# A change to a kernel

A Trainium2 kernel in Tile. Each change is traced through the code before it is run; then its result is given, and at the end why.

## The inputs

The reference program's inputs, by name, type and shape:

~~~text
x: float32 [2, 256, 256]
ctx_1024: float32 [2, 4096, 256]
mask_BxS2_bk0: bool [2, 4096]
mask_BxS2_ik0: int32 [2, 4096]
L0_xattn_Wq: float32 [256, 256]
L0_xattn_bq: float32 [256]
L0_xattn_Wk: float32 [256, 256]
L0_xattn_bk: float32 [256]
L0_xattn_Wv: float32 [256, 256]
L0_xattn_bv: float32 [256]
L0_xattn_Wo: float32 [256, 256]
L0_xattn_bo: float32 [256]
L0_attn_scale1: float32 [256]
L0_attn_scale2: float32 [256]
L0_attn_gamma: float32 [256]
L0_attn_qkv_w: float32 [768, 256]
L0_attn_proj_w: float32 [256, 256]
L0_attn_proj_b: float32 [256]
L0_attn_conv1_w: float32 [512, 256]
L0_attn_conv1_b: float32 [512]
L0_attn_conv2_w: float32 [256, 512]
L0_attn_conv2_b: float32 [256]
L0_ffn_w1_w: float32 [1024, 256]
L0_ffn_w1_s: float32 [1024]
L0_ffn_w2_w: float32 [1024, 256]
L0_ffn_w2_s: float32 [1024]
L0_ffn_h1_w: float32 [1024, 1024]
L0_ffn_h1_s: float32 [1024]
L0_ffn_h2_w: float32 [1024, 1024]
L0_ffn_h2_s: float32 [1024]
L0_ffn_w3_w: float32 [256, 1024]
L0_ffn_w3_s: float32 [256]
L1_xattn_Wq: float32 [256, 256]
L1_xattn_bq: float32 [256]
L1_xattn_Wk: float32 [256, 256]
L1_xattn_bk: float32 [256]
L1_xattn_Wv: float32 [256, 256]
L1_xattn_bv: float32 [256]
L1_attn_Wq: float32 [256, 256]
L1_attn_Wk: float32 [256, 256]
L1_attn_Wv: float32 [256, 256]
L1_attn_gamma: float32 [1]
L1_ffn_gate_w: float32 [8, 256]
L1_ffn_w_gate: float32 [8, 128, 256]
L1_ffn_w_up: float32 [8, 128, 256]
L1_ffn_w_down: float32 [8, 256, 128]
L2_xattn_Wq: float32 [256, 256]
L2_xattn_bq: float32 [256]
L2_xattn_Wk: float32 [256, 256]
L2_xattn_bk: float32 [256]
L2_xattn_Wv: float32 [256, 256]
L2_xattn_bv: float32 [256]
L2_attn_W_k: float32 [256, 256]
L2_attn_W_v: float32 [256, 256]
L2_attn_W_o: float32 [256, 256]
L2_ffn_router_w: float32 [256, 8]
L2_ffn_router_b: float32 [8]
L2_ffn_routed_w1: float32 [8, 256, 128]
L2_ffn_routed_w3: float32 [8, 256, 128]
L2_ffn_routed_w2: float32 [8, 128, 256]
L2_ffn_shared_w1: float32 [2, 256, 128]
L2_ffn_shared_w3: float32 [2, 256, 128]
L2_ffn_shared_w2: float32 [2, 128, 256]
L3_xattn_q_w: float32 [256, 256]
L3_xattn_q_b: float32 [256]
L3_xattn_k_w: float32 [256, 256]
L3_xattn_k_b: float32 [256]
L3_xattn_v_w: float32 [256, 256]
L3_xattn_v_b: float32 [256]
L3_attn_Wq: float32 [256, 256]
L3_attn_Wk: float32 [256, 256]
L3_attn_Wv: float32 [512, 256]
L3_attn_Wg: float32 [512, 256]
L3_attn_Wo: float32 [256, 512]
L3_attn_gnorm_w: float32 [128]
L3_ffn_wq: float32 [256, 256]
L3_ffn_bq: float32 [256]
L3_ffn_wk: float32 [256, 256]
L3_ffn_bk: float32 [256]
L3_ffn_wv: float32 [256, 256]
L3_ffn_bv: float32 [256]
L3_ffn_wo: float32 [256, 256]
L3_ffn_bo: float32 [256]
L3_ffn_ln1_g: float32 [256]
L3_ffn_ln1_b: float32 [256]
L3_ffn_ln2_g: float32 [256]
L3_ffn_ln2_b: float32 [256]
L3_ffn_wr: float32 [256, 8]
L3_ffn_w1: float32 [8, 256, 1024]
L3_ffn_b1: float32 [8, 1024]
L3_ffn_w2: float32 [8, 1024, 256]
L3_ffn_b2: float32 [8, 256]
~~~

## The kernel

This version passes the check below. Parts that the changes do not touch are left out, as marked.

~~~python
# ... lines 1 to 4 stand in the diff
import concourse.tile as tile
from concourse import mybir
from concourse.bass_utils import run_bass_kernel_spmd
F32 = mybir.dt.float32
F32R = mybir.dt.float32r
BF16 = mybir.dt.bfloat16
U8 = mybir.dt.uint8
I32 = mybir.dt.int32
AF = mybir.ActivationFunctionType
ALU = mybir.AluOpType
AX = mybir.AxisListType
PSUM = bass.MemoryType.PSUM
DRAM = bass.MemoryType.DRAM
P = 128
B, S, D, L = 2, 256, 256, 4096
NTOK = B * S
NT = NTOK // P
QT = S // P
HEADS, HD = 16, 16
# ... lines 24 to 29 left out
STACK = 6 * HD
# ... lines 31 to 123 left out
    for i, parts in enumerate(SLOTS):
        at = 0
        for name, r, n, _ in parts:
# ... lines 127 to 176 left out
    eye = np.eye(P, dtype=np.float32)
    tri = (p[:, None] <= p[None, :]).astype(np.float32)
    diag = (p[:, None] // HD == p[None, :] // HD).astype(np.float32)
    slot = np.broadcast_to(p.astype(np.float32), (P, P))
    first = np.broadcast_to(8.0 - np.arange(8, dtype=np.float32), (P, 8))
    half = np.where(p[:, None, None] // HD + 8 * np.arange(2)[None, :, None] == np.arange(HEADS)[None, None, :], -0.5, 0.0)
# ... lines 183 to 201 left out
    at, places = 0, {}
# ... lines 203 to 206 left out
COL_AT, NCOL = _places([(n, k) for n, k, _ in COLS])
ROW_AT, NROW = _places([(n, k) for n, k, _ in ROWS])
CONST_AT, NCONST = _places([(n, c.shape[1]) for n, c in _consts()])
def host_arrays(a):
    w = np.zeros((len(SLOTS), P, SLOT), np.float32)
    for i, parts in enumerate(SLOTS):
        at = 0
        for _, r, n, layout in parts:
            w[i, :, at : at + r * n] = layout(a).reshape(P, r * n)
            at += r * n
    cols = np.zeros((P, NCOL), np.float32)
# ... lines 218 to 220 left out
    ctx = a["ctx_1024"].reshape(B * L, D)
    return {
# ... lines 223 to 227 left out
        "w": w,
        "cols": cols,
# ... lines 230 to 235 stand in the diff
    def __getitem__(self, k):
        return Pair(self.h[k], self.l[k])
    def rearrange(self, *a, **k):
        return Pair(self.h.rearrange(*a, **k), self.l.rearrange(*a, **k))
    def to_broadcast(self, shape):
        return Pair(self.h.to_broadcast(shape), self.l.to_broadcast(shape))
class Weight:
    def __init__(self, k, name):
        self.k, self.name = k, name
        self.slot, self.at, self.r, self.n = PART_AT[name]
        self.got = {}
    def __call__(self, c, lo=0, hi=None):
        a, b = c * self.n + lo, c * self.n + (self.n if hi is None else hi)
        i = a // 512
        assert (b - 1) // 512 == i
        if i not in self.got:
            self.got[i] = self.k.load_weight(self.slot, self.at + i * 512)
        return self.got[i][:, a - i * 512 : b - i * 512]
# ... lines 254 to 267 stand in the diff
    def __init__(self, ctx, tc, ins, out):
        self.tc, self.nc, self.ins, self.out = tc, tc.nc, ins, out
        self.n = 0
        pool = lambda name, **k: ctx.enter_context(tc.tile_pool(name=name, **k))
        self.pools = {c: pool(c, bufs=n) for c, (_, n) in CLASSES.items()}
        self.fix = pool("fix", bufs=1)
# ... lines 274 to 280 stand in the diff
    def t(self, pool, shape, tag, dt=F32, **k):
        self.n += 1
        return pool.tile(shape, dt, tag=tag, name=f"{tag}_{self.n}", **k)
    def tile(self, cls, shape, dt=F32):
        assert int(np.prod(shape[1:])) * SIZE[dt] <= CLASSES[cls][0], (cls, shape)
        return self.t(self.pools[cls], shape, cls, dt)
    def small(self, shape, tag, dt=F32, **k):
        return self.t(self.sm, shape, tag, dt, **k)
    def pair(self, cls, n=512):
        t = self.tile(cls, [P, 2, n], F32R)
        return Pair(t[:, 0, :], t[:, 1, :])
    def psum(self, cls="mm"):
        return self.t(self.ps[cls], [P, 512], cls)
    def psum2(self, cls="mm"):
        return self.psum(cls).rearrange("p (t d) -> p t d", t=2)
    def weight(self, name):
        if name not in self.wts:
            self.wts[name] = Weight(self, name)
        return self.wts[name]
    def load_weight(self, slot, at):
        raw = self.tile("raw", [P, 512])
# ... lines 302 to 306 left out
        at = COL_AT[name][0] + i
        return self.cols[:, at : at + n]
    def col_pair(self, name, i=0, n=1):
        at = COL_AT[name][0] + i
        return self.colp[:, at : at + n]
    def row(self, name, at=0, n=None):
        a, size = ROW_AT[name]
        n = n or size
        r = self.tile("t2", [P, n]) if n > 256 else self.t(self.rowp, [P, n], "row")
        load = self.nc.sync.dma_start(r, self.ins["rows"][0:1, a + at : a + at + n].to_broadcast([P, n]))
# ... lines 317 to 323 left out
        load = self.nc.sync.dma_start(c, self.ins["consts"][:, a + at : a + at + n])
# ... lines 325 to 327 left out
    def after(self, inst, gate=None):
        gate = gate or self.gate
        self.tc.add_manual_dep(inst.ins, gate.ins.name, mybir.DependencyInfo(mybir.DependencyClass.Sync, mybir.DependencyReason.DATA), reason="not before its stage")
    def copy(self, out, in_):
        self.flip ^= 1
        if self.flip:
            self.nc.vector.tensor_copy(out, in_)
        else:
            self.nc.scalar.copy(out, in_)
    def split(self, dst, src, low=None):
        self.nc.scalar.copy(dst.h, src)
        (low or self.nc.gpsimd).tensor_tensor(dst.l, src, f32(dst.h), ALU.subtract)
    def split_v(self, dst, src):
        self.nc.vector.tensor_copy(dst.h, src)
        self.nc.gpsimd.tensor_tensor(dst.l, src, f32(dst.h), ALU.subtract)
    def split_ps(self, dst, ps, bias=None, scale=None):
        nc = self.nc
        if bias is not None:
            nc.scalar.activation(dst.h, ps, AF.Identity, bias=bias)
            nc.vector.scalar_tensor_tensor(dst.l, ps, bias, f32(dst.h), ALU.add, ALU.subtract)
        elif scale is not None:
            nc.scalar.activation(dst.h, ps, AF.Identity, scale=scale)
            nc.vector.scalar_tensor_tensor(dst.l, ps, scale, f32(dst.h), ALU.mult, ALU.subtract)
# ... lines 351 to 358 stand in the diff
    def chain(self, ps, terms):
        for i, (a, b) in enumerate(terms):
            self.mm3(ps, a, b, i == 0, i == len(terms) - 1)
    def proj_t(self, ps, w, xT, m):
        self.chain(ps, [(w(c, m * P, (m + 1) * P), x) for c, x in enumerate(xT)])
    def proj(self, ps, xT, t, w, lo=0, hi=None):
        self.chain(ps, [(x[:, t * P : (t + 1) * P], w(c, lo, hi)) for c, x in enumerate(xT)])
    def proj_both(self, xT, w):
        ps = self.psum2()
        for t in range(QT):
            self.proj(ps[:, t, :], xT, t, w)
        return ps
# ... lines 371 to 383 left out
        xn = self.tile("t2", [P, QT, D])
# ... lines 385 to 402 left out
                u = self.tile("t2", [P, 2, S])
# ... lines 404 to 413 left out
    def proj_t_all(self, w, xT, bias=None, scale=None):
        out = self.pair("t4").rearrange("p (c n) -> p c n", c=2)
        ps = self.psum2()
# ... lines 417 to 429 left out
        xb = self.tile("t2", [P, QT, D])
        self.nc.gpsimd.tensor_tensor(xb, x, self.both(row), ALU.add)
        return xb
    def context_t(self, at):
        out = []
        for c in range(2):
            raw = self.tile("raw", [P, 512])
            self.nc.sync.dma_start(raw, self.ins["ctxT"][c * P : (c + 1) * P, at : at + 512])
            out.append(self.pair("ctx"))
            self.split(out[c], raw)
        return out
    def x_queries(self, b, pre, scale):
        nc = self.nc
        xnT = self.normed_t(self.x[b])
        qT = self.proj_t_all(self.weight(f"{pre}.wq"), xnT, bias=f"{pre}.bq")
        qk = self.proj_t_all(self.weight(f"{pre}.wk"), qT, scale=scale)
        ps = self.psum()
        self.chain(ps[0:1, :S], [(self.col_pair(f"{pre}.bk", c), qT[c]) for c in range(2)])
        qrow = self.tile("t2", [1, S])
        nc.vector.tensor_scalar(qrow, ps[0:1, :S], scale, None, ALU.mult)
        ps = self.psum()
# ... lines 451 to 455 left out
    def x_scores(self, b, queries, masked=False):
# ... lines 457 to 460 left out
        for k in range(8):
            at = b * L + k * 512
            cT = self.context_t(at)
            if masked:
# ... lines 465 to 475 stand in the diff
                    nc.vector.reduce_max(mx[:, q, k : k + 1], part, axis=AX.X)
                else:
                    nc.vector.tensor_scalar(part, ps, qb[:, q : q + 1], LEAST, ALU.add, ALU.max, accum_out=mx[:, q, k : k + 1])
        return s, mx
    def x_exp(self, scores):
        nc = self.nc
# ... lines 482 to 517 stand in the diff
        for t in range(QT):
            self.nc.vector.scalar_tensor_tensor(y[:, t, :], ps[:, t, :], ri[:, t : t + 1], xb[:, t, :], ALU.mult, ALU.add)
        self.x[b] = y
    def x_plain_out(self, b, pre, oT, ri):
        xb = self.add_row(self.x[b], self.row(f"{pre}.bv"))
        self.scaled_plus(b, self.proj_both(oT, self.weight(f"{pre}.wv")), ri, xb)
    def x0_bias(self):
        ps = self.psum()
# ... lines 526 to 530 left out
        xb = self.add_row(self.x[b], self.bo)
        cT = self.proj_t_all(self.weight("x0.wv"), oT)
# ... lines 533 to 536 left out
        xr = self.tile("t2", [P, QT, D])
# ... lines 538 to 543 left out
        return self.transposed(self.tiles(xr), scale=scale)
    def a0(self, b):
        nc = self.nc
        wq, wkv, proj = (self.weight(f"a0.{n}") for n in ("q", "kv", "proj"))
# ... lines 548 to 552 left out
        ps = self.psum2()
        for m in range(2):
            self.proj_t(ps[:, m, :], wq, xrT, m)
        sq = self.tile("t2", [P, 2, S])
        nc.scalar.activation(sq, ps, AF.Square)
        qT = self.tile("t2", [P, 2, S])
        nc.scalar.activation(qT, sq, AF.Exp, scale=-0.5)
        kx = self.tile("t2", [P, QT, D])
        v = self.tile("t2", [P, QT, 2, P])
# ... lines 562 to 564 left out
            sq = self.tile("t2", [P, 256])
# ... lines 566 to 568 left out
        kv = self.tile("t2", [P, 2, 256])
# ... lines 570 to 579 left out
        o = self.tile("t2", [P, QT, D])
# ... lines 581 to 594 left out
        oT = self.transposed(self.tiles(o))
        ps = self.proj_both(oT, proj)
        y = self.tile("t2", [P, QT, D])
        u = self.tile("t2", [P, QT, D])
# ... lines 599 to 602 left out
        hT = []
# ... lines 604 to 608 left out
            g = self.tile("t2", [P, S])
# ... lines 610 to 612 left out
        base = self.tile("t2", [P, QT, D])
        nc.gpsimd.tensor_tensor(base, x, y, ALU.add)
        ps = self.proj_both(hT, conv2)
        u = self.tile("t2", [P, QT, D])
# ... lines 617 to 620 left out
    def f0_in(self, b, h):
        nc = self.nc
        w1, w2 = self.weight("f0.w1"), self.weight("f0.w2")
        xnT = self.normed_t(self.x[b])
        for m in range(8):
# ... lines 626 to 628 left out
            g = self.tile("t2", [P, 2, S])
            nc.scalar.activation(g[:, 0, :], ps[:, 0, :], AF.Silu, scale=self.col("f0.w1", m))
            nc.vector.scalar_tensor_tensor(g[:, 1, :], ps[:, 1, :], self.col("f0.w2", m), g[:, 0, :], ALU.mult, ALU.mult)
# ... lines 632 to 638 stand in the diff
            w = self.weight(f"f0.{name}.{i}")
            pss = [self.psum() for m in range(2)]
            for c in range(8):
                for m in range(2):
                    self.mm3(pss[m], w(c, m * P, (m + 1) * P), h[c], c == 0, c == 7)
# ... lines 644 to 650 stand in the diff
    def f0_out(self, b, h):
        nc = self.nc
        ps = self.proj_both([x[:, b * S : (b + 1) * S] for x in h], self.weight("f0.w3"))
        u = self.tile("t2", [P, QT, D])
# ... lines 655 to 658 left out
    def a1(self, b):
# ... lines 660 to 662 left out
        xnT = self.transposed(self.tiles(xn))
# ... lines 664 to 667 left out
        base = self.tile("t2", [P, QT, D])
        nc.gpsimd.tensor_tensor(base, self.x[b], xn, ALU.add)
        ps = self.psum2()
        for t in range(QT):
            self.chain(ps[:, t, :], [(gT[c][:, t * P : (t + 1) * P], fT[c]) for c in range(2)])
        nm = self.small([P, QT], "nm2")
        nc.vector.tensor_reduce(nm, ps, axis=AX.X, op=ALU.max, negate=True)
        p = self.tile("t2", [P, QT, S])
        su = self.small([P, QT], "su2")
# ... lines 677 to 680 left out
        pT = self.transposed(self.tiles(p))
        ps = self.psum2()
# ... lines 683 to 685 left out
        u = self.tile("t2", [P, QT, D])
# ... lines 687 to 690 left out
    def logits(self, xT, gate, bias=None):
        nc = self.nc
        ps = self.psum()
        self.chain(ps[:8, :S], [(self.col_pair(gate, 8 * c, 8), xT[c]) for c in range(2)])
        lgT = self.tile("t2", [8, S])
        nc.scalar.copy(lgT, ps[:8, :S])
        ps = self.psum()[:, : QT * 8].rearrange("p (t e) -> p t e", t=QT)
# ... lines 698 to 711 left out
        nc.vector.reduce_max(mx, v, axis=AX.X)
        at = self.small([P, n, 8], "fm_at")
# ... lines 714 to 716 left out
        nc.vector.reduce_max(most, at, axis=AX.X)
# ... lines 718 to 728 left out
        xnT = self.normed_t(self.x[b])
# ... lines 730 to 737 left out
        wg, wu = self.weight("f1.wg"), self.weight("f1.wu")
        hs = [self.tile("big", [P, 8 * P]) for t in range(QT)]
# ... lines 740 to 744 left out
                g = self.tile("t2", [P, 512])
# ... lines 746 to 752 left out
        ps = self.psum2()
# ... lines 754 to 761 left out
    def thirds(self, parts, v, tmp):
        nc = self.nc
        nc.scalar.copy(parts[0], v)
        nc.vector.tensor_tensor(tmp, v, parts[0], ALU.subtract)
# ... lines 766 to 772 stand in the diff
        return dst
    def stack(self, rows, cls):
        halves = [self.tile(cls, [rows, HEADS // 2, S], BF16) for i in range(2)]
        for x in halves:
            self.after(self.nc.gpsimd.memset(x[STACK:rows, :, :], 1.0))
        return halves
    def fill(self, halves, src, order):
        for n, x in enumerate(halves):
            for i, c in enumerate(order):
                part = src[c, n * P : (n + 1) * P, :].rearrange("(h r) t -> r h t", r=HD)
# ... lines 783 to 786 left out
    def mh_queries(self, w, xT, bias, tag, cls):
        nc = self.nc
        ps = self.psum2()
        q = self.tile("t2", [P, 2, S])
        for m in range(2):
            self.proj_t(ps[:, m, :], w, xT, m)
            nc.vector.tensor_scalar(q[:, m, :], ps[:, m, :], self.col(bias, m), 0.25, ALU.add, ALU.mult)
        src = self.parts_out(q, tag)
        qs = self.stack(STACK + 4, cls)
        for x in qs:
# ... lines 797 to 823 stand in the diff
        nc.vector.tensor_tensor(tmp, nm, parts[:, 0, :], ALU.subtract)
        nc.vector.tensor_copy(parts[:, 1, :], tmp)
        nc.vector.tensor_tensor(parts[:, 2, :], tmp, parts[:, 1, :], ALU.subtract)
        for jj in range(2):
            ps = self.psum("tp")
            for i in range(4):
# ... lines 830 to 839 stand in the diff
            p = self.tile(cls, [P, 4, S])
            for hp in range(2):
                ps = self.psum2()
# ... lines 843 to 849 stand in the diff
                    lhsT=v(k, j),
                    rhs=p[:, j, :],
# ... lines 852 to 862 stand in the diff
        ri = self.small([P, QT, 4], "mh_ri")
        nc.vector.reciprocal(ri, ps4[:, :, :, HD])
        nc.vector.tensor_mul(
            o[:, :, g * 64 : (g + 1) * 64].rearrange("p t (j d) -> p t j d", j=4),
            ps4[:, :, :, :HD],
            ri.unsqueeze(3).to_broadcast([P, QT, 4, HD]),
        )
    def a2_merged(self):
        nc = self.nc
        wk, wv = self.weight("a2.wkT"), self.weight("a2.wv")
        u = self.tile("t2", [P, 2, P])
# ... lines 874 to 879 left out
    def a2(self, b):
        nc = self.nc
        wk, wo = self.weight("a2.wkT"), self.weight("a2.wo")
        rows = STACK + 6
        xnT = self.normed_t(self.x[b])
        ps = self.psum2()
        for m in range(2):
            self.proj_t(ps[:, m, :], wk, xnT, m)
        q = self.tile("t2", [P, 2, S])
        nc.vector.tensor_copy(q, ps)
        sq = self.tile("t2", [P, 2, S])
        nc.scalar.activation(sq, ps, AF.Square)
        src = self.parts_out(q, f"qd2{b}")
        ps = self.psum()
        for m in range(2):
# ... lines 895 to 901 stand in the diff
        ks, qs = self.stack(rows, "big"), self.stack(rows, "big")
        self.fill(ks, src, KEY_PARTS)
        self.fill(qs, src, QUERY_PARTS)
# ... lines 905 to 907 left out
        v = self.tile("t2", [P, QT, HEADS, HD + 1])
        self.after(nc.gpsimd.memset(v[:, :, :, HD], 1.0))
        ps = self.proj_both(xnT, wk)
        for t in range(QT):
            self.copy(v[:, t, :, :HD], ps[:, t, :].rearrange("p (h d) -> p h d", d=HD))
        o = self.tile("t2", [P, QT, D])
# ... lines 914 to 920 stand in the diff
        for c in range(2):
            self.mm3(ps[:, c, :], self.bd[:, c, :], oT[c])
        self.split_ps(mT, ps)
# ... lines 924 to 926 left out
    def f2_gates(self, b):
        nc = self.nc
        xnT = self.normed_t(self.x[b])
# ... lines 930 to 942 left out
        h2 = self.small([P, QT, 8], "gh")
# ... lines 944 to 949 left out
        hs = [self.tile("big", [P, 8 * P]) for t in range(QT)]
        shared = self.tile("t2", [P, QT, 2 * P])
# ... lines 952 to 956 left out
                g = self.tile("t2", [P, 512])
# ... lines 958 to 964 left out
            g = self.tile("t2", [P, 256])
# ... lines 966 to 968 left out
    def f2_down(self, b, hs, shared):
        w2, s2 = self.weight("f2.w2"), self.weight("f2.s2")
        hT = self.transposed(hs, 8, "big") + self.transposed(self.tiles(shared), 2, "big")
        self.down(b, hT, [w2(e) for e in range(8)] + [s2(e) for e in range(2)])
    def kv_setup(self):
# ... lines 974 to 980 stand in the diff
        nc.gpsimd.memset(mf, 1.0)
# ... lines 982 to 1062 stand in the diff
        turn = self.const("turn", self.tile("t2", [P, 2 * S])).rearrange("p (i n) -> p i n", i=2)
        qT = self.tile("t2", [P, 2, S])
        kT = self.tile("t4", [P, 2, 2, S])
        self.after(nc.gpsimd.memset(kT[64:, 0, :, :], 0.0))
        self.after(nc.gpsimd.memset(kT[:64, 1, :, :], 0.0))
        for i, n in enumerate("qk"):
# ... lines 1069 to 1075 stand in the diff
            if i == 0:
                nc.gpsimd.tensor_tensor(qT, u, w, ALU.add)
# ... lines 1078 to 1094 stand in the diff
            c = h // 2
            ps = self.psum2()
            for t in range(QT):
                nc.tensor.matmul(ps[:, t, :], lhsT=kT[:, h % 2, c, t * P : (t + 1) * P], rhs=qT[:, c, :], start=True, stop=True)
            aT.append(self.tile("t2", [P, 2, S]))
            nc.vector.tensor_mul(aT[h], ps, decay)
        for t in range(QT):
# ... lines 1102 to 1105 left out
            sq = self.tile("t2", [P, 4, P])
# ... lines 1107 to 1112 left out
            u = self.tile("t2", [P, 4, P])
            nc.vector.tensor_mul(u, ps, rs.unsqueeze(2).to_broadcast([P, 4, P]))
# ... lines 1115 to 1136 stand in the diff
        self.after(nc.gpsimd.memset(v[:, :, :, HD], 1.0))
        ps = self.proj_both(hT, wv)
        for t in range(QT):
            nc.vector.tensor_add(v[:, t, :, :HD], ps[:, t, :].rearrange("p (h d) -> p h d", d=HD), bv)
        o = self.tile("t2", [P, QT, D])
# ... lines 1142 to 1151 stand in the diff
        nc.vector.tensor_add(y, self.proj_both(oT, wo), xb)
        base = self.new_x(b)
        nc.gpsimd.tensor_tensor(base, self.x[b], y, ALU.add)
        h2 = self.layernorm(y)
        nc.vector.tensor_mul(h2, h2, self.both(self.row("f3.g2")))
        nc.gpsimd.tensor_tensor(h2, h2, self.both(self.row("f3.c2")), ALU.add)
        return h2, base
    def moe(self, h2s, base):
# ... lines 1160 to 1162 left out
        for b in range(B):
            hT = self.transposed(self.tiles(h2s[b]))
# ... lines 1165 to 1167 left out
        nc.vector.reduce_max(mx, lg, axis=AX.X)
# ... lines 1169 to 1171 left out
        su = sm("r_su", 1)
        nc.vector.reduce_sum(su, pr, axis=AX.X)
# ... lines 1174 to 1176 left out
        _, hot1 = self.first_max(pr, "a")
        _, hot2 = self.first_max(self.without(lg, hot1), "b")
        nc.vector.tensor_copy(m[:, :, :8], hot1)
        nc.vector.tensor_copy(m[:, :, 8:], hot2)
        ps = self.psum()
# ... lines 1182 to 1204 left out
        gate, gk = sm("r_gate"), sm("r_gk")
# ... lines 1206 to 1212 left out
        self.gate = nc.vector.tensor_scalar(place, place, -1.0, None, ALU.add)
# ... lines 1214 to 1218 left out
        pm = []
        gT = [self.pair("big") for e in range(8)]
        for i in range(NT):
            pm.append(self.tile("ctx", [P, 8, cap], F32R))
            gm = self.tile("t4", [P, 8, cap])
# ... lines 1224 to 1232 left out
        for half in range(2):
# ... lines 1234 to 1243 left out
        for e in range(8):
# ... lines 1245 to 1251 left out
                h = self.tile("t2", [P, 512])
# ... lines 1253 to 1260 left out
            ps = self.psum("acc")
            self.chain(ps[:, :D], [(hT[f], w2(f)) for f in range(8)])
            u = self.tile("t2", [P, D])
# ... lines 1264 to 1270 stand in the diff
        for b in range(B):
            ps = self.psum2()
# ... lines 1273 to 1275 left out
            o = self.tile("t2", [P, QT, D])
# ... lines 1277 to 1280 left out
        self.eye = self.const("eye")
# ... lines 1282 to 1286 left out
        self.cols = self.t(self.fix, [P, NCOL], "cols")
# ... lines 1288 to 1299 left out
        self.ones = one.to_broadcast([P, P])
        self.first, self.diag = self.const("first"), self.const("diag")
        self.half = self.const("half").rearrange("p (m h) -> p m h", m=2)
# ... lines 1303 to 1307 left out
    def x_layer(self, pre, scale, masked, out, then, between=None):
# ... lines 1309 to 1311 left out
        for b in range(B):
            e, ri = self.x_exp(s[b])
            oT = self.x_values(b, e)
# ... lines 1315 to 1317 left out
    def run(self):
        self.setup()
        self.kv_setup()
        self.x_layer("x0", 1.0 / 16.0, True, self.x0_out_first, self.a0)
        self.a0(1)
# ... lines 1323 to 1331 stand in the diff
        self.a1(1)
        g = [self.f1_gates(b) for b in range(B)]
# ... lines 1334 to 1351 stand in the diff
            self.x0_bias()
        self.x0_out(b, oT, ri)
def kernel(**inputs):
    arrays = host_arrays({k: np.asarray(v) for k, v in inputs.items()})
    nc = bacc.Bacc("TRN2", target_bir_lowering=False, num_devices=1)
    ins = {n: nc.dram_tensor(f"in_{n}", a.shape, mybir.dt.from_np(a.dtype), kind="ExternalInput").ap() for n, a in arrays.items()}
# ... lines 1358 to 1362 left out
~~~

## The check

Each version is built for the chip and then run in the instruction-level simulator with its race detector on. The run must end, and the outputs must be finite and agree with the reference within bounds. A version can fail by a data race, a semaphore race, a deadlock, NaN or inf, wrong values, a read of memory that it has not written, or a refusal by the build. The simulator fills memory that was never written with NaN and refuses most reads of bytes that still belong to an earlier tile. Tile gives a tile its slot at its first write; tiles of one tag take their slots in the order in which the code first writes them, while other ready work may be reordered; a deadlock over slots is found when the kernel is built. The race detector takes semaphore waits and drains, with what follows from them, as order. Queue order serves between TensorE's matmuls and transposes, except in the row-tile case below; on another engine it does not order a compute instruction's write after an earlier compute instruction's read, whatever the distance. It also counts as data races, when nothing orders them, two engines on one PSUM bank and 32-partition quadrant, reads included; two matmuls from different row tiles of one tiling mode into one bank and quadrant; and two Pool instructions in which different Q7 cores both read or both write the same 16 partitions, the cores being counted from each operand's start partition. A wait on an engine's compute instruction covers its earlier compute instructions. Most reads of SBUF or PSUM bytes last written under another tensor's name are refused, padding included.

## Change 1, to the kernel above

~~~diff
--- before.py
+++ after.py
@@ -1,4 +1,5 @@
 from contextlib import ExitStack
+from functools import partial
 import numpy as np
 import concourse.bacc as bacc
 import concourse.bass as bass
@@ -230,6 +231,9 @@
         "rows": np.concatenate([a[key].reshape(-1) for _, _, key in ROWS])[None, :],
         "consts": np.ascontiguousarray(np.concatenate([c for _, c in _consts()], axis=1)),
     }
+def run(steps):
+    for _ in steps:
+        pass
 class Pair:
     def __init__(self, h, l):
         self.h, self.l = h, l
@@ -254,14 +258,15 @@
 def f32(ap):
     return ap.bitcast(F32)
 CLASSES = {
-    "big": (4096, 16),
+    "big": (4096, 12),
     "ctx": (4096, 4),
-    "t4": (4096, 6),
+    "t4": (4096, 5),
     "pt": (4096, 2),
-    "w": (4096, 10),
+    "w": (4096, 11),
     "t2": (2176, 9),
-    "raw": (2048, 4),
-    "kp": (4352, 1),
+    "raw": (2048, 3),
+    "fill": (4096, 4),
+    "fv": (2176, 3),
 }
 SIZE = {F32: 4, F32R: 4, BF16: 2, U8: 1, I32: 4}
 class Perceiver:
@@ -274,7 +279,7 @@
         self.xp = pool("x", bufs=2)
         self.rowp = pool("row", bufs=3)
         self.sm = pool("small", bufs=2)
-        self.ps = {c: pool(f"ps_{c}", bufs=n, space=PSUM) for c, n in (("mm", 4), ("tp", 2), ("acc", 2))}
+        self.ps = {c: pool(f"ps_{c}", bufs=n, space=PSUM) for c, n in (("mm", 4), ("tp", 2), ("acc", 1), ("fill", 1))}
         self.dram = pool("dram", bufs=1, space=DRAM)
         self.flip, self.gate = 0, None
         self.wts = {}
@@ -351,8 +356,8 @@
         else:
             nc.scalar.copy(dst.h, ps)
             nc.vector.tensor_tensor(dst.l, ps, f32(dst.h), ALU.subtract)
-    def mm3(self, ps, a, b, start=True, stop=True):
-        mm = self.nc.tensor.matmul
+    def mm3(self, ps, a, b, start=True, stop=True, shared=False):
+        mm = partial(self.nc.tensor.matmul, skip_group_check=shared)
         mm(ps, lhsT=a.h, rhs=b.h, start=start, stop=False)
         mm(ps, lhsT=a.h, rhs=b.l, start=False, stop=False)
         mm(ps, lhsT=a.l, rhs=b.h, start=False, stop=stop)
@@ -465,11 +470,12 @@
                 gone = self.tile("t2", [P, 512], U8)
                 nc.sync.dma_start(gone, self.ins["keep"][b : b + 1, k * 512 : (k + 1) * 512].to_broadcast([P, 512]))
                 nc.vector.tensor_scalar(gone, gone, 0.0, None, ALU.is_equal)
-            s.append(self.tile("big", [P, QT, 512]))
+            if k % 2 == 0:
+                s.append([self.tile("big", [P, 2, 512]) for q in range(QT)])
             for q in range(QT):
                 ps = self.psum()
                 self.chain(ps, [(qk[c][:, q * P : (q + 1) * P], cT[c]) for c in range(2)])
-                part = s[k][:, q, :]
+                part = s[k // 2][q][:, k % 2, :]
                 if masked:
                     nc.scalar.activation(part, ps, AF.Identity, bias=qb[:, q : q + 1])
                     nc.vector.copy_predicated(part, gone, self.neg.to_broadcast([P, 512]))
@@ -482,36 +488,35 @@
         s, mx = scores
         nm = self.small([P, QT], "nm")
         nc.vector.tensor_reduce(nm, mx, axis=AX.X, op=ALU.max, negate=True)
-        su = self.small([P, QT, 8], "su")
-        for k in range(8):
+        su = self.small([P, QT, 4], "su")
+        for k in range(4):
             for q in range(QT):
-                nc.scalar.activation(s[k][:, q, :], s[k][:, q, :], AF.Exp, bias=nm[:, q : q + 1], accum_out=su[:, q, k : k + 1])
+                nc.scalar.activation(s[k][q], s[k][q], AF.Exp, bias=nm[:, q : q + 1], accum_out=su[:, q, k : k + 1])
         ri = self.small([P, QT], "ri")
         nc.vector.reduce_sum(ri, su, axis=AX.X)
         nc.vector.reciprocal(ri, ri)
         return s, ri
     def x_values(self, b, s):
         nc = self.nc
-        acc = [self.psum("acc")[:, :S] for c in range(2)]
+        acc = self.psum2("acc")
         for k in range(0, L // P, 2):
             at = b * L + k * P
             raw = self.tile("raw", [P, 2, D])
             nc.sync.dma_start(raw, self.ins["ctx"][at : at + 2 * P, :].rearrange("(k p) d -> p k d", p=P))
             cx = self.pair("ctx").rearrange("p (k d) -> p k d", k=2)
-            self.split(cx, raw)
+            self.split_v(cx, raw)
             ps = self.psum2("tp")
             for kk in range(2):
                 at = (k + kk) % 4 * P
                 for q in range(QT):
-                    nc.tensor.transpose(ps[:, kk, q * P : (q + 1) * P], s[k // 4][:, q, at : at + P], self.eye)
+                    nc.tensor.transpose(ps[:, kk, q * P : (q + 1) * P], s[k // 8][q][:, k // 4 % 2, at : at + P], self.eye)
             pT = self.pair("pt").rearrange("p (k n) -> p k n", k=2)
             self.split_ps(pT, ps)
             for kk in range(2):
                 for c in range(2):
-                    self.mm3(acc[c], cx[:, kk, c * P : (c + 1) * P], pT[:, kk, :], k + kk == 0, k + kk == L // P - 1)
+                    self.mm3(acc[:, c, :], cx[:, kk, c * P : (c + 1) * P], pT[:, kk, :], k + kk + c == 0, k + kk == L // P - 1, shared=True)
         oT = self.pair("t4").rearrange("p (c n) -> p c n", c=2)
-        for c in range(2):
-            self.split_ps(oT[:, c, :], acc[c])
+        self.split_ps(oT, acc)
         return [oT[:, 0, :], oT[:, 1, :]]
     def scaled_plus(self, b, ps, ri, xb):
         y = self.new_x(b)
@@ -632,7 +637,7 @@
             if len(h) == m:
                 h.append(self.pair("big"))
             self.split_v(h[m][:, b * S : (b + 1) * S], g[:, 1, :])
-    def f0_mid(self, h, name):
+    def f0_mid(self, h, name, classes):
         nc = self.nc
         out = []
         for i in range(4):
@@ -644,7 +649,7 @@
             for m in range(2):
                 g = self.tile("t2", [P, NTOK])
                 nc.scalar.activation(g, pss[m], AF.Gelu, scale=self.col(f"f0.{name}", 2 * i + m))
-                out.append(self.pair("big"))
+                out.append(self.pair(classes[len(out) // 4]))
                 nc.vector.tensor_copy(out[-1].h, g)
                 nc.vector.tensor_tensor(out[-1].l, g, f32(out[-1].h), ALU.subtract)
         return out
@@ -766,7 +771,7 @@
         nc.vector.tensor_copy(parts[1], tmp)
         nc.vector.tensor_tensor(parts[2], tmp, parts[1], ALU.subtract)
     def parts_out(self, v, tag):
-        parts = self.tile("kp", [P, 3, 2, S], BF16)
+        parts = self.tile("t4", [P, 3, 2, S], BF16)
         self.thirds([parts[:, i, :, :] for i in range(3)], v, self.tile("t2", [P, 2, S]))
         dst = self.t(self.dram, [3, D, S], tag, BF16)
         self.nc.sync.dma_start(dst.rearrange("i (m p) t -> p i m t", p=P), parts)
@@ -797,27 +802,28 @@
             nc.gpsimd.memset(x[STACK : STACK + 3, :, :], 0.0)
         self.fill(qs, src, QUERY_PARTS)
         return qs
-    def mh_shift(self, qs, g, keys, rows, nk):
+    def mh_shift(self, qs, g, keys, rows, nk, tags=("tp",)):
         nc = self.nc
         w = min(nk, 512)
         pm = self.small([P, 4, QT, nk // w], f"pm{nk}", bufs=2)
         query = self.head(qs)
-        for j in range(4):
-            for t in range(QT):
-                lhsT = query(4 * g + j)[:rows, t * P : (t + 1) * P]
-                if w == 512:
-                    for k in range(nk // w):
-                        ps = self.psum("tp")
-                        nc.tensor.matmul(ps, lhsT=lhsT, rhs=keys(j, k * w, w), start=True, stop=True)
+        turn = 0
+        for k in range(nk // w):
+            for j in range(4):
+                ps = None
+                for t in range(QT):
+                    if ps is None or w == 512:
+                        ps = self.psum(tags[turn % len(tags)])
+                        turn += 1
+                    out = ps if w == 512 else ps[:, t * w : (t + 1) * w]
+                    nc.tensor.matmul(out, lhsT=query(4 * g + j)[:rows, t * P : (t + 1) * P], rhs=keys(j, k * w, w), start=True, stop=True)
+                    if w == 512:
                         nc.vector.reduce_max(pm[:, j, t, k : k + 1], ps, axis=AX.X)
-                else:
-                    if t == 0:
-                        ps = self.psum2("tp")
-                    nc.tensor.matmul(ps[:, t, :], lhsT=lhsT, rhs=keys(j, 0, w), start=True, stop=True)
-                    if t == QT - 1:
-                        nc.vector.reduce_max(pm[:, j, :, 0], ps, axis=AX.X)
+                if w < 512:
+                    nc.vector.reduce_max(pm[:, j, :, k], ps.rearrange("p (t n) -> p t n", t=QT), axis=AX.X)
+            yield
         nm = self.small([P, 4 * QT], "mh_nm", bufs=2)
-        nm_at = nc.vector.tensor_reduce(nm, pm.rearrange("p j t k -> p (j t) k"), axis=AX.X, op=ALU.max, negate=True)
+        nc.vector.tensor_reduce(nm, pm.rearrange("p j t k -> p (j t) k"), axis=AX.X, op=ALU.max, negate=True)
         parts = self.small([P, 3, 4 * QT], "mh_parts", BF16, bufs=2)
         tmp = self.small([P, 4 * QT], "mh_tmp", bufs=2)
         nc.vector.tensor_copy(parts[:, 0, :], nm)
@@ -830,10 +836,9 @@
                 nc.tensor.matmul(ps[STACK : STACK + 3, i * P : (i + 1) * P], lhsT=parts[:, :, 4 * jj + i], rhs=self.eyeb, start=True, stop=True)
             h = 4 * g + 2 * jj
             self.copy(qs[h // 8][STACK : STACK + 3, h % 8 : h % 8 + 2, :], ps[STACK : STACK + 3, :].rearrange("p (j n) -> p j n", j=2))
-        return nm_at
-    def mh_apply(self, qs, g, keys, rows, nk, v, o, cls, scale=1.0):
-        nc = self.nc
-        acc = self.psum("acc")
+    def mh_apply(self, qs, g, keys, rows, nk, v, o, cls, scale=1.0, acc="acc"):
+        nc = self.nc
+        acc = self.psum(acc)
         n = nk // P
         query = self.head(qs)
         for k in range(n):
@@ -843,7 +848,7 @@
                 for jj in range(2):
                     j = 2 * hp + jj
                     nc.tensor.matmul(ps[:, jj, :], lhsT=keys(j, k * P, P), rhs=query(4 * g + j)[:rows, :], start=True, stop=True)
-                nc.scalar.activation(p[:, 2 * hp : 2 * hp + 2, :], ps, AF.Exp, scale=scale)
+                self.mark = nc.scalar.activation(p[:, 2 * hp : 2 * hp + 2, :], ps, AF.Exp, scale=scale)
             for j in range(4):
                 nc.tensor.matmul(
                     acc[STRIP * j : STRIP * j + HD + 1, :S],
@@ -852,11 +857,12 @@
                     start=k == 0,
                     stop=k == n - 1,
                 )
+            yield
         self.ot_turn ^= 1
         oT = self.ots[self.ot_turn]
         for j in range(4):
             self.copy(oT[STRIP * j : STRIP * j + HD + 1, :], acc[STRIP * j : STRIP * j + HD + 1, :S])
-        ps = self.psum("acc")
+        ps = self.psum("tp")
         for t in range(QT):
             nc.tensor.transpose(ps[:, t * P : (t + 1) * P], oT[:, t * P : (t + 1) * P], self.eye)
         ps4 = ps[:, :S].rearrange("p (t j r) -> p t j r", t=QT, j=4)
@@ -895,7 +901,7 @@
             nc.tensor.matmul(ps[:HEADS, :S], lhsT=self.half[:, m, :], rhs=sq[:, m, :], start=m == 0, stop=m == 1)
         norm = self.tile("t2", [HEADS, 2, S])
         nc.vector.tensor_copy(norm[:, 0, :], ps[:HEADS, :S])
-        parts = self.tile("kp", [HEADS, 3, S], BF16)
+        parts = self.tile("t2", [HEADS, 3, S], BF16)
         self.thirds([parts[:, i, :] for i in range(3)], norm[:, 0, :], norm[:, 1, :])
         nd = self.t(self.dram, [3, HEADS, S], f"nd{b}", BF16)
         nc.sync.dma_start(nd.rearrange("i h t -> h i t"), parts)
@@ -914,7 +920,7 @@
         key = self.head(ks)
         for g in range(4):
             keys = lambda j, at, n: key(4 * g + j)[:, at : at + n]
-            self.mh_apply(qs, g, keys, rows, S, lambda k, j: v[:, k, 4 * g + j, :], o, "ctx", scale=0.5)
+            run(self.mh_apply(qs, g, keys, rows, S, lambda k, j: v[:, k, 4 * g + j, :], o, "ctx", scale=0.5))
         oT = self.transposed(self.tiles(o))
         mT = self.pair("t4").rearrange("p (c n) -> p c n", c=2)
         ps = self.psum2()
@@ -974,7 +980,6 @@
         nc = self.nc
         self.kd = [self.t(self.dram, [3, D, L], f"kd{b}", BF16) for b in range(B)]
         self.vd = [self.t(self.dram, [4, P, L // P, 4 * (HD + 1)], f"vd{b}") for b in range(B)]
-        self.kv_at = 0
         mi = self.tile("t2", [B * L // P, P], I32)
         nc.sync.dma_start(mi, self.ins["drop"].rearrange("b (k p) -> (b k) p", p=P))
         mf = self.tile("t2", [B * L // P, 4, P], BF16)
@@ -982,81 +987,103 @@
         nc.vector.tensor_scalar(mf[:, 3, :], mi, 0.0, -BIG, ALU.is_gt, ALU.mult)
         self.md = self.t(self.dram, [4, B, L], "md", BF16)
         nc.sync.dma_start(self.md.rearrange("r b (k p) -> (b k) r p", p=P), mf)
-    def kv(self, count):
-        nc = self.nc
-        wk, wv = Weight(self, "x3.wk"), Weight(self, "x3.wv")
-        for n in range(self.kv_at, self.kv_at + count):
-            b, n = n // 8, n % 8
-            cT = self.context_t(b * L + n * 512)
+    def kv(self):
+        nc = self.nc
+        wk, wv = (self.weight(f"x3.{n}") for n in ("wk", "wv"))
+        before = last = None
+        for n in range(B * L // 256):
+            b, at = n // (L // 256), n % (L // 256) * 256
+            raw = self.tile("fv", [P, 2, 256])
+            load = nc.sync.dma_start(raw, self.ins["ctxT"][:, n * 256 : (n + 1) * 256].rearrange("(c p) n -> p c n", p=P))
+            if before is not None:
+                self.after(load, before)
+            cT = self.pair("fill").rearrange("p (c n) -> p c n", c=2)
+            nc.vector.tensor_copy(cT.h, raw)
+            nc.gpsimd.tensor_tensor(cT.l, raw, f32(cT.h), ALU.subtract)
+            ps = self.psum2("fill")
             for m in range(2):
-                ps = self.psum()
-                self.chain(ps, [(wk(c, m * P, (m + 1) * P), cT[c]) for c in range(2)])
-                part = self.tile("kp", [P, 3, 512], BF16)
-                tmp = self.tile("t2", [P, 512])
+                self.chain(ps[:, m, :], [(wk(c, m * P, (m + 1) * P), cT[:, c, :]) for c in range(2)])
+            part = self.tile("fill", [P, 2, 3, 256], BF16)
+            tmp = self.tile("fv", [P, 2, 256])
+            for m in range(2):
                 bias = self.col("x3.bk", m)
-                nc.scalar.activation(part[:, 0, :], ps, AF.Identity, bias=bias)
-                nc.vector.scalar_tensor_tensor(tmp, ps, bias, part[:, 0, :], ALU.add, ALU.subtract)
-                nc.vector.tensor_copy(part[:, 1, :], tmp)
-                last = nc.gpsimd.tensor_tensor(part[:, 2, :], tmp, part[:, 1, :], ALU.subtract)
-                nc.sync.dma_start(self.kd[b].rearrange("i d n -> d i n")[m * P : (m + 1) * P, :, n * 512 : (n + 1) * 512], part)
-            v = self.tile("kp", [P, 4, 4, 4, HD + 1])
-            self.after(nc.gpsimd.memset(v[:, :, :, :, HD], 1.0), last)
-            for k in range(0, 4, 2):
-                ps = self.psum2()
-                for t in range(2):
-                    self.chain(ps[:, t, :], [(cT[c][:, (k + t) * P : (k + t + 1) * P], wv(c)) for c in range(2)])
-                for t in range(2):
-                    self.copy(v[:, :, k + t, :, :HD], ps[:, t, :].rearrange("p (g j d) -> p g j d", g=4, d=HD))
+                before = nc.scalar.activation(part[:, m, 0, :], ps[:, m, :], AF.Identity, bias=bias)
+                nc.vector.scalar_tensor_tensor(tmp[:, m, :], ps[:, m, :], bias, part[:, m, 0, :], ALU.add, ALU.subtract)
+            nc.vector.tensor_copy(part[:, :, 1, :], tmp)
+            nc.gpsimd.tensor_tensor(part[:, :, 2, :], tmp, part[:, :, 1, :], ALU.subtract)
+            for m in range(2):
+                nc.sync.dma_start(self.kd[b].rearrange("i d n -> d i n")[m * P : (m + 1) * P, :, at : at + 256], part[:, m, :, :])
+            ps = self.psum2("fill")
+            for k in range(2):
+                self.chain(ps[:, k, :], [(cT[:, c, k * P : (k + 1) * P], wv(c)) for c in range(2)])
+            v = self.tile("fv", [P, 4, 2, 4, HD + 1])
+            ones = nc.gpsimd.memset(v[:, :, :, :, HD], 1.0)
+            if last is not None:
+                self.after(ones, last)
+            for k in range(2):
+                last = nc.scalar.copy(v[:, :, k, :, :HD], ps[:, k, :].rearrange("p (g j d) -> p g j d", g=4, d=HD))
             nc.sync.dma_start(
-                self.vd[b][:, :, 4 * n : 4 * n + 4, :].rearrange("g p k e -> p g k e"),
+                self.vd[b][:, :, at // P : at // P + 2, :].rearrange("g p k e -> p g k e"),
                 v.rearrange("p g k j d -> p g k (j d)"),
             )
-        self.kv_at += count
-    def x3_keys(self, b, g, gate):
-        nc = self.nc
-        half = L // 2
-        ks = []
-        for j in range(4):
-            h = 4 * g + j
-            ks.append([self.tile("big", [STACK + 4, half], BF16) for i in range(2)])
-            for i, k in enumerate(ks[j]):
+    def x3_keys(self, b, g, gate=None):
+        nc = self.nc
+        n = L // 4
+        ks = [[self.tile("big", [STACK + 4, 2, n], BF16) for jj in range(2)] for i in range(4)]
+        for i in range(4):
+            cols = slice(i * n, (i + 1) * n)
+            for jj in range(2):
+                h, k = 4 * g + 2 * jj, ks[i][jj]
                 for r, c in enumerate(KEY_PARTS):
-                    self.after(nc.sync.dma_start(k[r * HD : (r + 1) * HD, :], self.kd[b][c, h * HD : (h + 1) * HD, i * half : (i + 1) * half]), gate)
-                self.after(nc.sync.dma_start(k[STACK:, :], self.md[:, b, i * half : (i + 1) * half]), gate)
-        return lambda j, at, n: ks[j][at // half][:, at % half : at % half + n]
+                    part = self.kd[b][c, h * HD : (h + 2) * HD, cols].rearrange("(h r) n -> r h n", r=HD)
+                    load = nc.sync.dma_start(k[r * HD : (r + 1) * HD, :, :], part)
+                    if gate is not None:
+                        self.after(load, gate)
+                more = self.md[:, b, cols].unsqueeze(1).to_broadcast([4, 2, n])
+                load = nc.sync.dma_start(k[STACK:, :, :], more)
+                if gate is not None:
+                    self.after(load, gate)
+        return lambda j, at, w: ks[at // n][j // 2][:, j % 2, at % n : at % n + w]
     def x3_values(self, b, g, gate):
         vs = []
         for i in range(4):
             vs.append(self.tile("t2", [P, 8, 4, HD + 1]))
             self.after(self.nc.sync.dma_start(vs[i].rearrange("p k j d -> p k (j d)"), self.vd[b][g, :, 8 * i : 8 * i + 8, :]), gate)
         return lambda k, j: vs[k // 8][:, k % 8, j, :]
-    def x3(self):
+    def x3(self, then):
         nc = self.nc
         rows = STACK + 4
         bv = self.row("x3.bv")
         steps = [(b, g) for b in range(B) for g in range(4)]
-        qs, xb, o, keys, gates = {}, {}, {}, {}, {}
+        qs, xb, o, keys, vals = {}, {}, {}, {}, {}
         def ready(i):
             b, g = steps[i]
             if g == 0:
                 xnT = self.normed_t(self.x[b])
-                gates.setdefault(0, self.gate)
                 xb[b] = self.add_row(self.x[b], bv)
                 qs[b] = self.mh_queries(self.weight("x3.wq"), xnT, "x3.bq", f"qd3{b}", "t4")
                 o[b] = self.tile("t2", [P, QT, D])
-            keys[i] = self.x3_keys(b, g, gates[0] if i == 0 else gates[i - 1])
-            gates[i] = self.mh_shift(qs[b], g, keys[i], rows, L)
-        ready(0)
+            gate = self.gate if i == 0 else self.mark if i > 1 else None
+            keys[i] = self.x3_keys(b, g, self.gate if i == 0 else None)
+            vals[i] = self.x3_values(b, g, self.gate if i == 0 else self.mark)
+            return self.mh_shift(qs[b], g, keys[i], rows, L)
+        run(ready(0))
         for i, (b, g) in enumerate(steps):
-            if i + 1 < len(steps):
-                ready(i + 1)
-            self.mh_apply(qs[b], g, keys.pop(i), rows, L, self.x3_values(b, g, gates[i]), o[b], "ctx")
+            apply = self.mh_apply(qs[b], g, keys.pop(i), rows, L, vals.pop(i), o[b], "ctx")
+            next(apply)
+            shift = ready(i + 1) if i + 1 < len(steps) else iter(())
+            for k, _ in enumerate(apply):
+                if k % 4 == 1:
+                    next(shift, None)
+            run(shift)
             if g == 3:
                 y = self.new_x(b)
                 nc.gpsimd.tensor_tensor(y, o[b], xb[b], ALU.add)
                 self.x[b] = y
+                then(b)
     def a3(self, b):
         nc = self.nc
+        ws = {f"a3.{n}": Weight(self, f"a3.{n}") for n in ("wq", "wqs", "wk", "wks", "wv", "wg", "wo")}
         gn = self.row("a3.gn")
         gw = gn.unsqueeze(1).to_broadcast([P, 4, P])
         xnT = self.normed_t(self.x[b])
@@ -1069,7 +1096,7 @@
             ps = [self.psum2(), self.psum2()]
             for j, w in enumerate((f"a3.w{n}", f"a3.w{n}s")):
                 for m in range(2):
-                    self.proj_t(ps[j][:, m, :], self.weight(w), xnT, m)
+                    self.proj_t(ps[j][:, m, :], ws[w], xnT, m)
             u, w = self.tile("t2", [P, 2, S]), self.tile("t2", [P, 2, S])
             nc.vector.tensor_mul(u, ps[0], self.both(turn[:, 0, :]))
             nc.vector.tensor_mul(w, ps[1], self.both(turn[:, 1, :]))
@@ -1078,17 +1105,17 @@
             else:
                 nc.gpsimd.tensor_tensor(kT[:64, 0, :, :], u[:64], w[:64], ALU.add)
                 nc.vector.tensor_tensor(kT[64:, 1, :, :], u[64:], w[64:], ALU.add)
-        v, gg = self.tile("big", [P, QT, 512]), self.tile("big", [P, QT, 512])
+        v, gg = self.tile("fill", [P, QT, 512]), self.tile("fill", [P, QT, 512])
         for i in range(QT):
             ps = self.psum()
-            self.proj(ps, xnT, i, self.weight("a3.wv"))
+            self.proj(ps, xnT, i, ws["a3.wv"])
             nc.vector.tensor_copy(v[:, i, :], ps)
             ps = self.psum()
-            self.proj(ps, xnT, i, self.weight("a3.wg"))
+            self.proj(ps, xnT, i, ws["a3.wg"])
             nc.scalar.activation(gg[:, i, :], ps, AF.Silu)
             g4 = gg[:, i, :].rearrange("p (h n) -> p h n", h=4)
             nc.gpsimd.tensor_tensor(g4, g4, gw, ALU.mult)
-        on = self.tile("big", [P, QT, 512])
+        on = self.tile("fill", [P, QT, 512])
         aT = []
         for h in range(4):
             decay = self.const("decay", self.tile("t2", [P, 512]), 512 * h, 512).rearrange("p (t n) -> p t n", t=2)
@@ -1115,22 +1142,22 @@
             nc.gpsimd.tensor_tensor(on[:, t, :], u.rearrange("p h n -> p (h n)"), gg[:, t, :], ALU.mult)
         onT = self.transposed(self.tiles(on), 4)
         y = self.new_x(b)
-        nc.vector.tensor_add(y, self.proj_both(onT, self.weight("a3.wo")), self.x[b])
+        nc.vector.tensor_add(y, self.proj_both(onT, ws["a3.wo"]), self.x[b])
         self.x[b] = y
     def f3_attn(self, b):
         nc = self.nc
         rows = STACK + 3
-        wk, wv, wo = (self.weight(f"f3.{n}") for n in ("wk", "wv", "wo"))
+        wk, wv, wo = (Weight(self, f"f3.{n}") for n in ("wk", "wv", "wo"))
         xn = self.layernorm(self.x[b])
         hT = self.transposed(self.tiles(self.layernorm(xn)), scale="f3.g1", bias="f3.c1")
-        qs = self.mh_queries(self.weight("f3.wq"), hT, "f3.bq", f"qdf{b}", "big")
+        qs = self.mh_queries(Weight(self, "f3.wq"), hT, "f3.bq", f"qdf{b}", "fill")
         kk = self.tile("t2", [P, 2, S])
         ps = self.psum2()
         for m in range(2):
             self.proj_t(ps[:, m, :], wk, hT, m)
             nc.vector.tensor_scalar(kk[:, m, :], ps[:, m, :], self.col("f3.bk", m), None, ALU.add)
         src = self.parts_out(kk, f"kdf{b}")
-        ks = self.stack(rows, "big")
+        ks = self.stack(rows, "fill")
         self.fill(ks, src, KEY_PARTS)
         bv = self.row("f3.bv").rearrange("p (h d) -> p h d", d=HD)
         v = self.tile("t2", [P, QT, HEADS, HD + 1])
@@ -1142,10 +1169,10 @@
         key = self.head(ks)
         for g in range(4):
             keys = lambda j, at, n, g=g: key(4 * g + j)[:, at : at + n]
-            self.mh_shift(qs, g, keys, rows, S)
+            run(self.mh_shift(qs, g, keys, rows, S))
         for g in range(4):
             keys = lambda j, at, n, g=g: key(4 * g + j)[:, at : at + n]
-            self.mh_apply(qs, g, keys, rows, S, lambda k, j: v[:, k, 4 * g + j, :], o, "ctx")
+            run(self.mh_apply(qs, g, keys, rows, S, lambda k, j: v[:, k, 4 * g + j, :], o, "ctx", acc="fill"))
         xb = self.add_row(xn, self.row("f3.bo"))
         oT = self.transposed(self.tiles(o))
         y = self.tile("t2", [P, QT, D])
@@ -1264,7 +1291,7 @@
             nc.vector.tensor_add(u, ps[:, :D], self.row("f3.b2", D * e, D))
             nc.vector.tensor_scalar(u, u, 1.0 - 0.2, None, ALU.mult)
             if e % 2 == 0:
-                yp = self.pair("big").rearrange("p (e d) -> p e d", e=2)
+                yp = self.pair("fill").rearrange("p (e d) -> p e d", e=2)
             ye.append(yp[:, e % 2, :])
             self.split(ye[e], u)
             self.gate = added
@@ -1323,9 +1350,8 @@
         h = []
         for b in range(B):
             self.f0_in(b, h)
-        self.kv(5)
-        h = self.f0_mid(h, "h1")
-        h = self.f0_mid(h, "h2")
+        h = self.f0_mid(h, "h1", ("big", "ctx"))
+        h = self.f0_mid(h, "h2", ("big", "big"))
         for b in range(B):
             self.f0_out(b, h)
         self.x_layer("x1", 1.0, False, lambda b, o, r: self.x_plain_out(b, "x1", o, r), self.a1)
@@ -1334,18 +1360,18 @@
         hs = [self.f1_up(*g[b]) for b in range(B)]
         for b in range(B):
             self.f1_down(b, hs[b])
-        self.kv(5)
         self.x_layer("x2", 4.0, False, lambda b, o, r: self.x_plain_out(b, "x2", o, r), lambda b: (self.a2_merged(), self.a2(b)))
         self.a2(1)
         g = [self.f2_gates(b) for b in range(B)]
         hs = [self.f2_up(*g[b]) for b in range(B)]
         for b in range(B):
             self.f2_down(b, *hs[b])
-        self.kv(6)
-        self.x3()
-        for b in range(B):
+        self.kv()
+        f = []
+        def then(b):
             self.a3(b)
-        f = [self.f3_attn(b) for b in range(B)]
+            f.append(self.f3_attn(b))
+        self.x3(then)
         self.moe([x for x, _ in f], [x for _, x in f])
     def x0_out_first(self, b, oT, ri):
         if b == 0:
~~~

### Trace

1. Hunks in order.
- `partial` import; module-level `run(steps)` drains a generator.
- CLASSES: big 16→12, t4 6→5, w 10→11, raw 4→3, kp removed, fill (4) and fv (3) added.
- PSUM: acc 2→1, fill 1.
- `mm3` gets `shared`.
- `x_scores`/`x_exp`: tiles `[P, 2, 512]` per query half; `su` has 4 columns.
- `x_values`: one acc bank; `split_v`.
- `f0_mid`: classes per output.
- `parts_out` moves to t4, norm parts to t2.
- `mh_shift`, `mh_apply` become generators; epilogue uses tp; `self.mark`.
- `kv` rewritten on fill/fv.
- `x3_keys` in quarters, `x3` interleaved with `then(b)`.
- `a3`, `f3_attn`: fresh `Weight`s, fill tiles, fill bank.
- moe `yp` in fill; `run` order changed.

2. Space. Before: 65536+16384+24576+8192+40960+19584+8192+4352 = 187776. After: 49152+16384+20480+8192+45056+19584+6144+16384+6528 = 187904. Growth is 128 bytes, and `su` shrinks. PSUM: 4+2+1+1 = 8 banks. Sizes: fv `v` is 4·2·4·17·4 = 2176; fill `part` is 3072; keys `[100, 2, 1024]` BF16 are 4096; t4 parts 3072; norm parts 1536. All fit.

3. Shared acc bank. Does c=1 accumulate onto stale data? Start is `k + kk + c == 0`, so only the first matmul at k=0, kk=0, c=0 clears the bits. The Trainium skill's PSUM page gives this idiom: `first_mm` only on the first matmul in the bank, later groups on disjoint columns overwrite where bits are clear. Columns are 0..255 and 256..511. The c=1 first matmul overwrites, then adds. `split_ps(oT, acc)` has `[P,2,256]` on both sides. Closed.

4. Scores in big. `s[b]` is read first in the loop, so both batches may be scored beforehand (the lines are left out): 16 tiles for 12 slots. Batch 0 takes 8, batch 1 takes 4 for k=0..3. At k=4 a tile is missing. The mm banks hold k=4,5; ctx holds k=6,7, so `x_values(0)` cannot write its `cx`. Its transposes need only tp and pt, however. Iterations 0 and 2 fill two pt slots, 4 and 6 fill two tp banks. That is exactly k//8 == 0, so `s[0][0]` for both q is released. Batch 1 writes k=4,5; the mm banks then take k=6,7, their ctx pairs free, and `cx` gets slots. `x_values` uses no mm bank and proceeds. No cycle.

5. Other big users. `f0_mid` h1: 8 inputs + 4 big = 12, 4 in ctx; h2: 4 + 8 = 12. `a2(0)` beside `s[1]`: 8 + 4 = 12. moe: gT 8, with yp's 4 in fill; its hidden lines are not judged. `a0`'s `hT` class is left out.

6. `x_exp` runs over `[P,2,512]`; four sums per q, all four columns written before `reduce_sum`. `x_values` index k=30: `s[3][q][:, 30//4%2 = 1, at]`, at = 2·128: chunk 7·512+256 = 3840 = 30·128. Right.

7. `mh_shift`. Each call is drained: `run` in f3, `next`/`run(shift)` in x3. w=512: one bank per (k,j,t), maximum into `pm[:, j, t, k]`; all 8 k filled. w=256: `ps` is made at t=0 and reused at t=1, and one reduce reads both halves. Start at t=1 clears bits, not data. The bodies after the last yield run at `run(shift)`, before `mh_apply` of that group. x3 counts: `next(apply)` does step 0; enumerate gives k=0..30; k%4==1 hits 8 times, matching 8 chunks.

8. `kv`. 32 trips; n=0: b=0, at=0; n=16: b=1, at=0; n=31: at=3840. fv holds raw, tmp, v = 3; fill holds cT and part. fv `v`: column HD by memset, the rest by `nc.scalar.copy` for k=0,1: wholly written. `kd` and `vd` cover all columns. The bank has PE, ScalarE and VectorE on it; the accesses of each `ps` are to one tensor, whose same-bank pairs of two engines are serialized, and the next `ps` waits for the slot. Each GpSimd operand is SBUF: raw, cT.h, cT.l, tmp, part, v. Closed.

9. `x3_keys`. Quarter i, pair jj: rows `r*HD`, source `(h r) n -> r h n` gives `[16, 2, 1024]`; mask `[4, 2, 1024]`. 96+4 rows are written. Lookup: at=3584, w=512: i=3, offset 512. Group i+1 gets 4 free slots, then waits for quarter 0 of group i, released by apply steps 0..7, which need nothing of group i+1. The apply epilogue uses tp after the shift's chunk tiles and before the two of `run(shift)`; the chunk tiles need only keys and queries. No cycle. The local `gate` in `ready` is unused, harmless.

10. t2 with `then(0)`. After `ready(4)`, `xb[1]` and four value tiles are held; `o[1]` takes its slot only at apply(4)'s end, so 4 of 9 are free. apply(4) cannot overtake, because mm tiles are first written in code order. `a3(0)`: turn, u, w, qT = 4. Decay stage at h=2: qT, aT0, aT1, decay fill the four; aT2 needs one. qT is last read by the h=3 score matmuls, which need only kT and mm banks (four), so they can run and free it. At h=3: aT0..2 and decay; aT3 needs aT0's slot. Is that reachable?

11. The reads of aT stand in lines 1102 to 1105, left out; the surrounding code has one `ps` per t. With two mm banks free for t=0 and t=1, the h=0 products of both can run as ready work and free aT0. Later `sq` waits only for aT reads, likewise ready. No forced cycle is shown, though the margin is thin.

12. `f3_attn(0)`: 5 + xn + q + tmp = 8; later xn, v, o: 8, and xb 9; y after xn, v, o are released. h2 stays: x3 then has h2, xb, o and 6 slots for values: current four plus two, the rest as quarters end. t4: qs1 2 + hT + parts = 4; onT 2 + qs1 2 = 4. fill: a3 v, gg, on = 3; f3 qs, ks = 4 after those are released. w: a3 needs 4+4+2 = 10 of 11.

13. `mh_apply` epilogue in tp: the transposes write 256 columns before `ps4` is read. Strips read by `copy` on two engines lie in different quadrants. In x3 the shift rows of group i+1 are other heads' bytes, after apply(i) in code. `f3` uses `acc="fill"` after `kv`.

14. Weighed: no certain fault. The riskiest new accesses are batch 1's scores into 12 big slots, closed by `s[k // 8][q]` being released after four transpose rounds that two pt and two tp slots allow, and `a3(0)`'s t2 tiles, which depend on ready matmuls running ahead. A slot deadlock is the main remaining risk; the forecast is a pass.

Verdict before the run: it passes the check (chance of passing: 70 in 100).

### Result

The version passed the check.

## Why change 1 passed

A near version deadlocked:

~~~text
DeadlockException: Deadlock detected!
Tile w_2878_13486 (needed by I-13487, InstTensorCopy from kernel.py::343) is waiting for a slot of tag 'w' of pool 'w' (bufs=11); all of that tag's slots are held by w_2793_13147, w_2795_13164, w_2801_13188, w_2803_13205, w_2810_13231, w_2812_13236, w_2815_13249, w_2817_13254, w_2850_13365, w_2852_13370, w_2869_13439.
Tile raw_3873_17491 (needed by I-17492, InstDMACopy from kernel.py::307) is waiting for a slot of tag 'raw' of pool 'raw' (bufs=3); all of that tag's slots are held by raw_2877_13484, raw_2887_13532, raw_2972_13862.
[cut]
~~~

From that version to this one (the hunks that bear on the fault; 4 others are left out):

~~~diff
--- before.py
+++ after.py
@@ -1084,4 +1084,5 @@
     def a3(self, b):
         nc = self.nc
+        ws = {f"a3.{n}": Weight(self, f"a3.{n}") for n in ("wq", "wqs", "wk", "wks", "wv", "wg", "wo")}
         gn = self.row("a3.gn")
         gw = gn.unsqueeze(1).to_broadcast([P, 4, P])
@@ -1096,5 +1097,5 @@
             for j, w in enumerate((f"a3.w{n}", f"a3.w{n}s")):
                 for m in range(2):
-                    self.proj_t(ps[j][:, m, :], self.weight(w), xnT, m)
+                    self.proj_t(ps[j][:, m, :], ws[w], xnT, m)
             u, w = self.tile("t2", [P, 2, S]), self.tile("t2", [P, 2, S])
             nc.vector.tensor_mul(u, ps[0], self.both(turn[:, 0, :]))
@@ -1105,15 +1106,15 @@
                 nc.gpsimd.tensor_tensor(kT[:64, 0, :, :], u[:64], w[:64], ALU.add)
                 nc.vector.tensor_tensor(kT[64:, 1, :, :], u[64:], w[64:], ALU.add)
-        v, gg = self.tile("big", [P, QT, 512]), self.tile("big", [P, QT, 512])
+        v, gg = self.tile("fill", [P, QT, 512]), self.tile("fill", [P, QT, 512])
         for i in range(QT):
             ps = self.psum()
-            self.proj(ps, xnT, i, self.weight("a3.wv"))
+            self.proj(ps, xnT, i, ws["a3.wv"])
             nc.vector.tensor_copy(v[:, i, :], ps)
             ps = self.psum()
-            self.proj(ps, xnT, i, self.weight("a3.wg"))
+            self.proj(ps, xnT, i, ws["a3.wg"])
             nc.scalar.activation(gg[:, i, :], ps, AF.Silu)
             g4 = gg[:, i, :].rearrange("p (h n) -> p h n", h=4)
             nc.gpsimd.tensor_tensor(g4, g4, gw, ALU.mult)
-        on = self.tile("big", [P, QT, 512])
+        on = self.tile("fill", [P, QT, 512])
         aT = []
         for h in range(4):
@@ -1142,13 +1143,13 @@
         onT = self.transposed(self.tiles(on), 4)
         y = self.new_x(b)
-        nc.vector.tensor_add(y, self.proj_both(onT, self.weight("a3.wo")), self.x[b])
+        nc.vector.tensor_add(y, self.proj_both(onT, ws["a3.wo"]), self.x[b])
         self.x[b] = y
     def f3_attn(self, b):
         nc = self.nc
         rows = STACK + 3
-        wk, wv, wo = (self.weight(f"f3.{n}") for n in ("wk", "wv", "wo"))
+        wk, wv, wo = (Weight(self, f"f3.{n}") for n in ("wk", "wv", "wo"))
         xn = self.layernorm(self.x[b])
         hT = self.transposed(self.tiles(self.layernorm(xn)), scale="f3.g1", bias="f3.c1")
-        qs = self.mh_queries(self.weight("f3.wq"), hT, "f3.bq", f"qdf{b}", "big")
+        qs = self.mh_queries(Weight(self, "f3.wq"), hT, "f3.bq", f"qdf{b}", "fill")
         kk = self.tile("t2", [P, 2, S])
         ps = self.psum2()
~~~

The riskiest place is `then(b)`, which puts `a3(0)` and `f3_attn(0)` before the applies of batch 1's x3 groups. `self.weight` memoizes and `Weight.got` keeps tiles, so a cached weight stays live until its last reader, `a3(1)` or `f3_attn(1)`.

The a3 weights need 4 tiles for `wq`, `wqs`, `wk`, `wks`, 4 for `wv` and `wg`, and 2 for `wo`: 10. `f3.wq` makes 11, which fills `"w": (4096, 11)`; `f3.wk` is the twelfth. The message fits: eleven `w` tiles are held, ending in `w_2869_13439`, and `w_2878_13486` waits. The names behind the ids are inferred from code order. `x3.wq` is likely not among them, since `ready(4)` reads it before `then(0)`. The `raw` line is likely a consequence: `raw_2877_13484` cannot be released before its copy into `w_2878_13486`.

Here `ws = {...Weight(self, ...)}` and `Weight(self, f"f3.{n}")` make fresh tiles per call, so the ten are free after `a3(0)`. Each of them is free as soon as its own last reader in that call is done, so the ten need not all be live at once. The deciding rule, that a slot is held until its tile's last reader, comes from the code's cache and the message. The build stops there, so no program reaches a chip.

The trace in hindsight. The forecast was right. The pass rests on the steps that follow slots, but the one that mattered most is too short: step 12 says "a3 needs 4+4+2 = 10 of 11", which is the right count of the tiles loaded, though fresh ones need not all be live at once, yet it leaves out f3's four weights and never says that the fresh `Weight` objects end the ten tiles' lives. Step 14 therefore names other risks as the greatest. Step 11 rests on left-out lines, step 4 on the left-out loop of `x_layer`, and step 13 on `STRIP`, whose value is not printed. The pass settles the slot doubts of steps 4 and 10 to 12 for the build, and nothing about timing.

To carry over. When a change moves per-batch stages in between a loop's batches, add up every memoized weight tile that a later batch reads again, and compare the total over all stages in between with the pool's `bufs`.
